# A change to a kernel

A Trainium2 kernel in Tile for eight cores. Each change is traced through the code before it is run; then its result is given, and at the end why.

## The inputs

From the reference program:

~~~python
kernel_name = 'mk_sandwich_d1_jaxref_r4_f5bb2b'
~~~

The reference program's inputs, by name, type and shape, before any split over the cores:

~~~text
L0_attn_x: bfloat16 [8, 512, 256]
L0_attn_Wqk_t: bfloat16 [256, 256]
L0_attn_Wv_t: bfloat16 [256, 256]
L0_attn_Wo_t: bfloat16 [256, 256]
L0_attn_tau_t: bfloat16 [16, 1, 1]
L0_attn_Wqk_c: bfloat16 [256, 256]
L0_attn_Wv_c: bfloat16 [256, 256]
L0_attn_Wo_c: bfloat16 [256, 256]
L0_attn_tau_c: bfloat16 [8, 1, 1]
L0_attn_ln1_w: bfloat16 [256]
L0_attn_ln1_b: bfloat16 [256]
L0_attn_ln2_w: bfloat16 [256]
L0_attn_ln2_b: bfloat16 [256]
L0_attn_gamma1: bfloat16 [256]
L0_attn_gamma2: bfloat16 [256]
L0_ffn_w_router: bfloat16 [256, 8]
L0_ffn_w1: bfloat16 [8, 256, 1024]
L0_ffn_b1: bfloat16 [8, 1024]
L0_ffn_w2: bfloat16 [8, 1024, 256]
L0_ffn_b2: bfloat16 [8, 256]
~~~

## The kernel

This version passes the check below. Parts that the changes do not touch are left out, as marked.

~~~python
import concourse.bass as bass
from concourse import mybir
from concourse.libnrt import TRN2_NUM_CORES_PER_NODE as NODE
from concourse.libnrt import PhysicalAddress, get_dma_mask_from_physical, logical_to_physical_core_id
BF = mybir.dt.bfloat16
F = mybir.dt.float32
U32 = mybir.dt.uint32
I16 = mybir.dt.int16
I32 = mybir.dt.int32
ET = mybir.EngineType
A = mybir.AluOpType
AF = mybir.ActivationFunctionType
X = mybir.AxisListType.X
EPS = 1e-5
NSB = 8
WHY = "counts of this core's 512 tokens, bounded by construction"
def phys(logical, node):
    return logical_to_physical_core_id(logical, node, trn_type="TRN2")
def mask(src, dst, node):
    return get_dma_mask_from_physical(phys(src, node), phys(dst, node))
def input_shard_spec():
    return {"L0_attn_x": (("core_a", "core_b", "hbm"), None, None)}
def kernel(tc, ins, outs):
    nc = tc.nc
    def behind(inst, prev):
        tc.add_manual_dep(inst.ins, prev.ins.name, mybir.DependencyInfo(mybir.DependencyClass.NoSync, mybir.DependencyReason.DATA))
    with tc.tile_pool(name="cp", bufs=1) as cp, tc.tile_pool(name="sp", bufs=2) as sp:
        ap_cm = tc.tile_pool(name="ap", bufs=2)
        wp = ap_cm.__enter__()
        pp_cm = tc.tile_pool(name="pp", bufs=1, space=bass.MemoryType.PSUM)
        pp = pp_cm.__enter__()
        n_ps = [0]
        def big(dt=F):
            n_ps[0] += 1
            return pp.tile([128, 1024 if dt == F else 2048], dt, name=f"big{n_ps[0]}", tag="big", bufs=2)
        def one(tag, dt=F):
            n_ps[0] += 1
            return pp.tile([128, 512 if dt == F else 1024], dt, name=f"{tag}{n_ps[0]}", tag=tag, bufs=3 if tag == "sb" else 1)
        def sm(dt=F):
            return one("sb", dt)
        x = cp.tile([128, 4, 256], BF, name="x")
# ... lines 42 to 44 left out
        rows1 = cp.tile([4, 128], BF, name="rows1")
        rows = cp.tile([84, 128], BF, name="rows")
        tau_b = cp.tile([128, 16], BF, name="tau_b")
        def loadw(name, dst):
            nc.sync.dma_start(out=dst, in_=ins[name].rearrange("(k p) e -> p k e", p=128))
        def loadrow(dst, name):
            nc.sync.dma_start(out=dst, in_=ins[name].rearrange("(k p) -> k p", p=128))
        wt = wp.tile([128, 2, 512], BF, name="wt", bufs=1)
# ... lines 53 to 57 left out
        wr = cp.tile([128, 2, 8], BF, name="wr")
        loadw("L0_ffn_w_router", wr[:])
        gam = wp.tile([128, 2, 256], BF, name="gam", bufs=1)
        nc.sync.dma_start(out=gam[:, 0, :], in_=ins["L0_attn_gamma1"][:].partition_broadcast(128))
        wo_t = wp.tile([128, 2, 264], BF, name="wo_t", bufs=1)
        loadw("L0_attn_Wo_t", wo_t[:, :, 0:256])
        nc.sync.dma_start(out=gam[:, 1, :], in_=ins["L0_attn_gamma2"][:].partition_broadcast(128))
        wo_c = wp.tile([128, 2, 264], BF, name="wo_c", bufs=1)
        loadw("L0_attn_Wo_c", wo_c[:, :, 0:256])
        tauc_b = cp.tile([128, 8], BF, name="tauc_b")
        nc.sync.dma_start(out=tauc_b[:], in_=ins["L0_attn_tau_c"].rearrange("h a b -> (a b h)").partition_broadcast(128))
# ... lines 69 to 72 left out
        wqk_c = wp.tile([128, 2, 256], BF, name="wqk_c", bufs=1)
        loadw("L0_attn_Wqk_c", wqk_c[:])
        wv_c = wp.tile([128, 2, 256], BF, name="wv_c", bufs=1)
        loadw("L0_attn_Wv_c", wv_c[:])
        w1 = cp.tile([128, 8, 2, 1024], BF, name="w1")
        w2 = cp.tile([128, 8, 8, 256], BF, name="w2")
# ... lines 79 to 81 left out
        ident = cp.tile([128, 128], BF, name="ident")
        epst = cp.tile([128, 1], F, name="epst")
        eps2 = cp.tile([128, 1], F, name="eps2")
        wrm = wp.tile([128, 512], BF, name="wrm", bufs=1)
        qA = wp.tile([128, 4, 16, 32], BF, name="qA", bufs=1)
        qB = wp.tile([128, 4, 16, 32], BF, name="qB", bufs=1)
        V = wp.tile([128, 4, 16, 17], BF, name="V", bufs=1)
        onesF = wp.tile([128, 128], F, name="onesF", bufs=1)
        cmask = wp.tile([128, 128], F, name="cmask", bufs=1)
        iota8 = cp.tile([128, 4, 8], F, name="iota8")
        utri = cp.tile([128, 128], BF, name="utri")
        onesB = cp.tile([128, 128], BF, name="onesB")
        iota1 = cp.tile([128, 512], I16, name="iota1")
        every = cp.tile([128, 8, 4, 256], BF, name="every")
        xg = cp.tile([128, 2, 2, 1024], BF, name="xg")
        yeb = [cp.tile([128, 2, 1024], BF, name=f"ye{i}") for i in range(2)]
        mv0 = cp.tile([128, 4, 2], F, name="mv0")
        r0 = cp.tile([128, 4, 1], F, name="r0")
        r1 = cp.tile([128, 4, 1], F, name="r1")
        nm1 = cp.tile([128, 4, 1], F, name="nm1")
        st16 = cp.tile([128, 16], F, name="st16")
        vec1 = cp.tile([128, 4], F, name="vec1")
        vec = cp.tile([128, 84], F, name="vec")
        xh = wp.tile([128, 4, 256], BF, name="xh", bufs=1)
        xT = wp.tile([128, 2, 512], BF, name="xT", bufs=1)
        lnT = wp.tile([128, 2, 512], BF, name="lnT", bufs=1)
        sq_ = wp.tile([128, 4, 16, 16], F, name="sq_", bufs=1)
        q2 = cp.tile([128, 4, 16], F, name="q2")
        rem = cp.tile([128, 4, 16], F, name="rem")
        aT = wp.tile([128, 4, 512], BF, name="aT", bufs=1)
        bT = wp.tile([128, 4, 512], BF, name="bT", bufs=1)
        y0h = wp.tile([128, 4, 256], BF, name="y0h", bufs=1)
        y0l = wp.tile([128, 4, 256], BF, name="y0l", bufs=1)
        Xc = cp.tile([128, 4, 8], F, name="Xc")
        XR = cp.tile([128, 4, 8], F, name="XR")
        csb = cp.tile([128, 8], F, name="csb")
        tauc = cp.tile([128, 2], F, name="tauc")
        att = wp.tile([128, 4, 256], BF, name="att", bufs=1)
        attT = wp.tile([128, 2, 512], BF, name="attT", bufs=1)
        Yb = []
        def Yv(t, n=256):
            return Yb[t // 2][:, (t % 2) * 512 : (t % 2) * 512 + n]
        def tsl(t):
            return slice(t * 128, t * 128 + 128)
        with tc.manual_schedule(engines={ET.PE, ET.DVE, ET.Activation, ET.Pool}):
            nc.scalar.preload_act_table_set("natural_log_exp_and_others")
            nc.vector.memset(wrm[:], 0.0)
            nc.gpsimd.memset(ident[:], 1.0)
            nc.gpsimd.affine_select(out=ident[:], in_=ident[:], compare_op=A.is_equal, fill=0.0, base=0,
                                    pattern=[[-1, 128]], channel_multiplier=1)
            nc.gpsimd.memset(epst[:], EPS)
            nc.gpsimd.memset(eps2[:], EPS * EPS)
            nc.vector.memset(qA[:, :, :, 16:32], 0.0)
            nc.vector.memset(qA[:, :, :, 19:22], -0.5)
            nc.vector.memset(V[:, :, :, 16:17], 1.0)
            nc.gpsimd.memset(qB[:, :, :, 16:32], 0.0)
            nc.gpsimd.memset(qB[:, :, :, 16:19], -0.5)
            scr = big()
            def warm0(n, cols=512):
                for _ in range(n):
                    nc.tensor.matmul(scr[:, 0:cols], lhsT=wrm[:, 0:128], rhs=wrm[:, 0:cols], start=True, stop=True)
            def xTt(t):
                for k in range(2):
                    nc.tensor.transpose(xps[:, k * 512 + t * 128 : k * 512 + t * 128 + 128], x[:, t, k * 128 : k * 128 + 128], ident[:])
            warm0(5)
            xps = one("sb", BF)
            sts = [sp.tile([128, 6], F, name="st", tag="st", bufs=4) for _ in range(4)]
            for t in range(5):
                if t < 4:
                    nc.vector.bn_stats(out=sts[t][:], in_=x[:, t, :])
                if t > 0:
                    nc.vector.bn_aggr(out=mv0[:, t - 1, :], in_=sts[t - 1][:])
                if t == 2:
                    nc.vector.tensor_scalar(out=st16[:], in0=tau_b[:], scalar1=-0.25, scalar2=1e-30, op0=A.mult, op1=A.max)
                if t == 3:
                    nc.vector.scalar_tensor_tensor(out=st16[:], in0=tau_b[:], scalar=0.25, in1=st16[:], op0=A.mult, op1=A.max)
            nc.scalar.activation(st16[:], st16[:], AF.Ln)
            nc.scalar.activation(st16[:], st16[:], AF.Exp, scale=0.5)
            for t in range(4):
                xTt(t)
                if t < 3:
                    warm0(1)
            nc.scalar.activation(r1[:], mv0[:, :, 1:2], AF.Ln, bias=eps2[:], scale=1.0 + EPS)
            nc.scalar.activation(r1[:], r1[:], AF.Exp, scale=-0.5)
            nc.vector.scalar_tensor_tensor(out=nm1[:], in0=mv0[:, :, 0:1], scalar=-1.0, in1=r1[:], op0=A.mult, op1=A.mult)
            vps = one("sb", BF)
            nc.tensor.transpose(vps[:, 0:4], rows1[:], ident[0:4, 0:4])
            warm0(2)
            for k in range(2):
                wv_ = wt[:, k, 0:256].rearrange("p (h d) -> p h d", d=16)
                nc.gpsimd.tensor_tensor(out=wv_, in0=wv_, in1=st16[:].unsqueeze(2).to_broadcast([128, 16, 16]), op=A.mult)
            for t in (0, 2, 3):
                nc.vector.tensor_scalar(out=xh[:, t, :], in0=x[:, t, :], scalar1=r1[:, t, :], scalar2=nm1[:, t, :],
                                        op0=A.mult, op1=A.add)
            nc.scalar.activation(xh[:, 1, :], x[:, 1, :], AF.Identity, scale=r1[:, 1, :], bias=nm1[:, 1, :])
            nc.vector.tensor_copy(out=vec1[:], in_=vps[:, 0:4])
            lps = [one("sb", BF), one("sb", BF)]
            for h in range(2):
# ... lines 180 to 184 left out
                nc.vector.tensor_scalar(out=lnT[:, 0, hs], in0=lps[h][:, 0:256], scalar1=vec1[:, 0:1],
                                        scalar2=vec1[:, 2:3], op0=A.mult, op1=A.add)
                nc.scalar.activation(lnT[:, 1, hs], lps[h][:, 256:512], AF.Identity, scale=vec1[:, 1:2],
                                     bias=vec1[:, 3:4])
# ... lines 189 to 192 left out
            def proj(ps, w, n):
                for t in range(4):
                    for k in range(2):
                        nc.tensor.matmul(ps[:, t * n : t * n + n], lhsT=lnT[:, k, t * 128 : t * 128 + 128], rhs=w[:, k, :],
                                         start=k == 0, stop=k == 1)
            pjt = {}
            def pq(g):
                return pjt[g].rearrange("p (t h d) -> p t h d", t=4, d=16)
            def projq(g):
                proj(pjt[g], wt[:, :, 64 * g : 64 * g + 64], 64)
            def hsl(g):
                return slice(4 * g, 4 * g + 4)
            def qsum(g):
                nc.vector.reduce_sum(out=q2[:, :, hsl(g)], in_=sq_[:, :, hsl(g), :], axis=X)
            def qsplit(g, n=1):
                hs = slice(4 * g, 4 * g + 4 * n)
                def col(q, i):
                    return q[:, :, hs, i : i + 1].rearrange("p t h o -> p t (h o)")
                nc.vector.tensor_copy(out=col(qA, 16), in_=q2[:, :, hs])
                nc.vector.tensor_copy(out=col(qB, 19), in_=q2[:, :, hs])
                nc.vector.tensor_tensor(out=rem[:, :, hs], in0=q2[:, :, hs], in1=col(qA, 16), op=A.subtract)
                nc.vector.tensor_tensor(out=col(qA, 17), in0=q2[:, :, hs], in1=col(qA, 16), op=A.subtract)
                nc.vector.tensor_tensor(out=col(qB, 20), in0=q2[:, :, hs], in1=col(qA, 16), op=A.subtract)
                nc.vector.tensor_tensor(out=col(qA, 18), in0=rem[:, :, hs], in1=col(qA, 17), op=A.subtract)
                nc.vector.tensor_tensor(out=col(qB, 21), in0=rem[:, :, hs], in1=col(qA, 17), op=A.subtract)
            def abT(g, act):
                ps = [one("sb", BF), one("sb", BF)]
                for j, src in enumerate((qA, qB)):
                    for t in range(4):
                        nc.tensor.transpose(ps[j][:, t * 128 : t * 128 + 128],
                                            src[:, t, 4 * g : 4 * g + 4, :].rearrange("p h d -> p (h d)"), ident[:])
                nc.vector.tensor_copy(out=aT[:, g, :], in_=ps[0][:, 0:512])
                if act:
                    nc.scalar.copy(out=bT[:, g, 256:512], in_=ps[1][:, 256:512])
                    nc.vector.tensor_copy(out=bT[:, g, 0:256], in_=ps[1][:, 0:256])
                else:
                    nc.vector.tensor_copy(out=bT[:, g, :], in_=ps[1][:, 0:512])
            for g in range(2):
                pjt[g] = one("sb")[:, 0:256]
                projq(g)
            nc.scalar.copy(out=qA[:, :, hsl(0), 0:16], in_=pq(0))
            nc.scalar.activation(sq_[:, :, hsl(0), :], qA[:, :, hsl(0), 0:16], AF.Square)
            nc.vector.tensor_copy(out=qB[:, :, hsl(0), 0:16], in_=pq(0))
            vp = big()
            proj(vp, wt[:, :, 256:512], 256)
            pj = one("sa")
            for g in (2, 3):
                pjt[g] = pj[:, 256 * (g - 2) : 256 * (g - 2) + 256]
                projq(g)
            nc.vector.tensor_copy(out=qA[:, :, hsl(1), 0:16], in_=pq(1))
            qsum(0)
            qsplit(0)
            for t in range(4):
                nc.scalar.copy(out=V[:, t, :, 0:16], in_=vp[:, t * 256 : t * 256 + 256].rearrange("p (h d) -> p h d", d=16))
            nc.scalar.activation(r0[:], mv0[:, :, 1:2], AF.Ln, bias=epst[:])
            nc.scalar.activation(r0[:], r0[:], AF.Exp, scale=-0.5)
            warm0(2)
            abT(0, True)
            for g in (2, 3):
                nc.vector.tensor_copy(out=qA[:, :, hsl(g), 0:16], in_=pq(g))
            nc.gpsimd.memset(onesB[:], 1.0)
            def sqp(g):
                nc.gpsimd.tensor_tensor(out=sq_[:, :, hsl(g), :], in0=qA[:, :, hsl(g), 0:16], in1=qA[:, :, hsl(g), 0:16], op=A.mult)
            sqp(1)
            for k in range(2):
                nc.gpsimd.tensor_tensor(out=wo_t[:, k, 0:256], in0=wo_t[:, k, 0:256], in1=gam[:, 0, :], op=A.mult)
            sqp(2)
            sqp(3)
            for k in range(2):
                nc.gpsimd.tensor_tensor(out=wo_c[:, k, 0:256], in0=wo_c[:, k, 0:256], in1=gam[:, 1, :], op=A.mult)
            NU = 24
            PS, E = {}, {}
            def S(u):
                pr_, n = divmod(u, 3)
                g = pr_ // 2
                ps = big()
                PS[u] = ps
                for i in range(2):
                    p = 32 * (2 * (pr_ % 2) + i)
                    for jb, o, c0 in (((2, 0, 256),), ((0, 0, 0),), ((1, 0, 128), (3, 384, 384)))[n]:
                        w = 512 - c0
                        nc.tensor.matmul(ps[:, 512 * i + o : 512 * i + o + w], lhsT=aT[p : p + 32, g, jb * 128 : jb * 128 + 128],
                                         rhs=bT[p : p + 32, g, c0:512], start=True, stop=True)
            def ex(u):
                w = 512 if u % 3 else 256
                E[u] = wp.tile([128, 2, w], BF, name="E", tag=f"E{w}", bufs=6 if u % 3 else 3)
                nc.scalar.activation(E[u][:], PS[u][:].rearrange("p (i n) -> p i n", i=2)[:, :, 0:w], AF.Exp, scale=2.0)
            def up(pr_, i, jb, ib):
                n, o = ((1, 128 * ib), (2, 128 * ib - 128), (0, 128 * ib - 256), (2, 384))[jb]
                return E[3 * pr_ + n][:, i, o : o + 128]
            lowb = {}
            def T(u):
                pr_, n = divmod(u, 3)
                blocks = [(i, a, b) for i in range(2) for a, b in (((2, 3),), ((0, 1), (0, 2), (0, 3)), ((1, 2), (1, 3)))[n]]
                ps = one("sb", BF)
                w = len(blocks) * 128
                Lt = wp.tile([128, w], BF, name="Lt", tag=f"L{w}", bufs=3)
                for q, (i, a, b) in enumerate(blocks):
                    nc.tensor.transpose(ps[:, q * 128 : q * 128 + 128], up(pr_, i, a, b), ident[:])
                    lowb[pr_, i, b, a] = Lt[:, q * 128 : q * 128 + 128]
                nc.vector.tensor_copy(out=Lt[:], in_=ps[:, 0:w])
            avt = {}
            def AV(pr_):
                g, hp = divmod(pr_, 2)
                if hp == 0:
                    avt[g] = one("sa")
                avv = avt[g][:, 0:272].rearrange("p (t h d) -> p t h d", t=4, h=4)
                for i in range(2):
                    for ib in range(4):
                        for jb in range(4):
                            e = up(pr_, i, jb, ib) if jb <= ib else lowb[pr_, i, jb, ib]
                            nc.tensor.matmul(avv[:, ib, 2 * hp + i, :], lhsT=e, rhs=V[:, jb, 2 * pr_ + i, :],
                                             start=jb == 0, stop=jb == 3)
                av = avv[:, :, 2 * hp : 2 * hp + 2, :]
                rc = wp.tile([128, 4, 2, 1], F, name="rc", tag="rc")
                nc.vector.reciprocal(out=rc[:], in_=av[:, :, :, 16:17])
                c0 = g * 64 + hp * 32
                nc.vector.tensor_tensor(out=att[:, :, c0 : c0 + 32].rearrange("p t (h d) -> p t h d", h=2),
                                        in0=av[:, :, :, 0:16], in1=rc[:].to_broadcast([128, 4, 2, 16]), op=A.mult)
            def attT_(k):
                ps = one("sb", BF)
                for t in range(4):
                    nc.tensor.transpose(ps[:, tsl(t)], att[:, t, k * 128 : k * 128 + 128], ident[:])
                if k == 0:
                    nc.vector.tensor_copy(out=attT[:, 0, :], in_=ps[:, 0:512])
                else:
                    nc.vector.tensor_copy(out=attT[:, k, 0:256], in_=ps[:, 0:256])
                    nc.scalar.copy(out=attT[:, k, 256:512], in_=ps[:, 256:512])
            def ypre(h):
                Yb.append(big())
                for t in (2 * h, 2 * h + 1):
                    nc.tensor.matmul(Yv(t), lhsT=ident[:], rhs=y0h[:, t, :], start=True, stop=False, skip_group_check=True)
                    nc.tensor.matmul(Yv(t), lhsT=ident[:], rhs=y0l[:, t, :], start=False, stop=False, skip_group_check=True)
                    nc.tensor.matmul(Yv(t, 264), lhsT=attT[:, 0, tsl(t)], rhs=wo_t[:, 0, :], start=False, stop=False, skip_group_check=True)
            def chain(g, n=1):
                for q in range(g, g + n):
                    nc.vector.tensor_copy(out=qB[:, :, hsl(q), 0:16], in_=qA[:, :, hsl(q), 0:16])
                    qsum(q)
                qsplit(g, n)
            def residual():
                y0 = sq_[:].rearrange("p t h d -> p t (h d)")
                for t in range(4):
                    nc.vector.tensor_scalar(out=y0[:, t, :], in0=x[:, t, :], scalar1=mv0[:, t, 0:1], scalar2=r0[:, t, :],
                                            op0=A.subtract, op1=A.mult)
                    nc.gpsimd.tensor_copy(out=y0h[:, t, :], in_=y0[:, t, :])
                    nc.gpsimd.tensor_tensor(out=y0l[:, t, :], in0=y0[:, t, :], in1=y0h[:, t, :], op=A.subtract)
            def router():
                ps = one("sb")
                for t in range(4):
                    for k in range(2):
                        nc.tensor.matmul(ps[:, t * 8 : t * 8 + 8], lhsT=xT[:, k, t * 128 : t * 128 + 128], rhs=wr[:, k, :],
                                         start=k == 0, stop=k == 1)
                for k in range(2):
                    nc.tensor.matmul(ps[:, 32:40], lhsT=onesB[:], rhs=wr[:, k, :], start=k == 0, stop=k == 1)
                nc.vector.tensor_copy(out=csb[:], in_=ps[:, 32:40])
                for t in range(4):
                    nc.vector.tensor_scalar(out=XR[:, t, :], in0=csb[:], scalar1=mv0[:, t, 0:1], scalar2=None, op0=A.mult)
                nc.vector.tensor_tensor(out=Xc[:].rearrange("p t e -> p (t e)"), in0=ps[:, 0:32],
                                        in1=XR[:].rearrange("p t e -> p (t e)"), op=A.subtract)
                nc.vector.tensor_tensor(out=XR[:], in0=Xc[:], in1=r0[:].to_broadcast([128, 4, 8]), op=A.mult)
            def wext(w, n):
                wT = wp.tile([128, 2, 256], BF, name="wT", tag="wT")
                ps = one("sb", BF)
                for k in range(2):
                    for j in range(2):
                        nc.tensor.transpose(ps[:, j * 256 + k * 128 : j * 256 + k * 128 + 128], w[:, k, j * 128 : j * 128 + 128], ident[:])
                nc.vector.tensor_copy(out=wT[:].rearrange("p j d -> p (j d)"), in_=ps[:, 0:512])
                return wT
            def wext2(w, wT):
                ps = one("sb")
                for k in range(2):
                    for j in range(2):
                        nc.tensor.matmul(ps[:, k * 8 : k * 8 + 8], lhsT=wT[:, j, k * 128 : k * 128 + 128], rhs=wr[:, j, :],
                                         start=j == 0, stop=j == 1)
                nc.vector.tensor_copy(out=w[:, :, 256:264], in_=ps[:, 0:16].rearrange("p (k e) -> p k e", e=8))
            wTs = {}
            def consts1():
                for hh in range(4):
                    nc.vector.tensor_scalar(out=tauc[32 * hh : 32 * hh + 32, :], in0=tauc_b[32 * hh : 32 * hh + 32, hh:8:4],
                                            scalar1=2.0 * 512.0 ** -0.5, scalar2=None, op0=A.mult)
                nc.gpsimd.memset(onesF[:], 1.0)
                nc.gpsimd.memset(cmask[:], -1e30)
                for hh in range(4):
                    nc.gpsimd.memset(cmask[32 * hh : 32 * hh + 32, 32 * hh : 32 * hh + 32], 0.0)
                for e in range(8):
                    nc.gpsimd.memset(iota8[:, :, e : e + 1], float(e))
                nc.gpsimd.memset(utri[:], 1.0)
                nc.gpsimd.affine_select(out=utri[:], in_=utri[:], compare_op=A.is_gt, fill=0.0, base=0,
                                        pattern=[[1, 128]], channel_multiplier=-1)
                nc.gpsimd.iota(iota1[:], pattern=[[1, 512]], base=0, channel_multiplier=0)
                for i in range(2):
                    nc.gpsimd.memset(yeb[i][:], 0.0)
                nc.gpsimd.memset(xg[:, :, :, 512:1024], 0.0)
            def vecs():
                ps = one("sb", BF)
                nc.tensor.transpose(ps[:, 0:84], rows[:], ident[0:84, 0:84])
                nc.vector.tensor_copy(out=vec[:], in_=ps[:, 0:84])
            side = {
                1: [router],
                2: [lambda: abT(1, False)],
                3: [lambda: chain(2, 2)],
                5: [lambda: wTs.update(t=wext(wo_t, "t"))],
                6: [lambda: wext2(wo_t, wTs["t"]), residual],
                8: [lambda: abT(2, False)],
                11: [lambda: wTs.update(c=wext(wo_c, "c")), consts1],
                12: [lambda: wext2(wo_c, wTs["c"]), vecs],
                14: [lambda: abT(3, False)],
                17: [lambda: attT_(0)],
            }
            S(0)
            S(1)
            ex(0)
            chain(1)
            avq = []
            for u in range(NU):
                if u + 2 < NU:
                    S(u + 2)
                if u + 1 < NU:
                    ex(u + 1)
                T(u)
                if avq:
                    AV(avq.pop())
                if u % 3 == 2:
                    avq.append(u // 3)
                for f in side.get(u, ()):
                    f()
            ypre(0)
            ypre(1)
            for a in avq:
                AV(a)
            attT_(1)
        def lntiles(name):
            return (cp.tile([128, 4, 2], F, name="mv" + name), cp.tile([128, 4, 1], F, name="r" + name),
                    cp.tile([128, 4, 1], F, name="nm" + name))
        def bn(src, mv, t):
            st = sp.tile([128, 6], F, name="st", tag="st", bufs=4)
            nc.vector.bn_stats(out=st[:], in_=src)
            nc.vector.bn_aggr(out=mv[:, t, :], in_=st[:])
        def rs(h, r, var, scale=1.0):
            hs = slice(2 * h, 2 * h + 2)
            nc.scalar.activation(r[:, hs, :], var[:, hs, :], AF.Ln, bias=epst[:], scale=scale)
            nc.scalar.activation(r[:, hs, :], r[:, hs, :], AF.Exp, scale=-0.5)
        def neg(h, nmr, mean, r):
            hs = slice(2 * h, 2 * h + 2)
            nc.vector.scalar_tensor_tensor(out=nmr[:, hs, :], in0=mean[:, hs, :], scalar=-1.0, in1=r[:, hs, :], op0=A.mult, op1=A.mult)
        gbw = one("sb")
        def warm(n, cols=512):
            for _ in range(n):
                nc.tensor.matmul(gbw[:, 0:cols], lhsT=ident[:], rhs=wt[:, 0, 0:cols], start=True, stop=True, skip_group_check=True)
        lcT = wp.tile([128, 2, 512], BF, name="lcT", bufs=1)
        qc = wp.tile([128, 4, 256], BF, name="qc", bufs=1)
        GI = wp.tile([128, 2, 128], F, name="GI", bufs=1)
        vT = wp.tile([128, 2, 512], BF, name="vT", bufs=1)
        L = wp.tile([128, 2, 128], F, name="L", bufs=1)
        nmx = cp.tile([128, 2], F, name="nmx")
        Pc = wp.tile([128, 2, 128], BF, name="Pc", bufs=1)
        den = cp.tile([128, 2], F, name="den")
        PW = wp.tile([128, 2, 264], BF, name="PW", bufs=1)
        mv2, r2, nm2 = lntiles("2")
        mv3, r3, nm3 = lntiles("3")
        _, r4, nm4 = lntiles("4")
        lgs = wp.tile([128, 4, 8], F, name="lgs", bufs=1)
        mc = wp.tile([128, 4, 8], F, name="mc", bufs=1)
        mx = cp.tile([128, 4, 8], F, name="mx")
        mi = cp.tile([128, 4, 8], U32, name="mi")
        x1 = cp.tile([128, 4, 256], F, name="x1")
        zh = cp.tile([128, 4, 256], BF, name="zh")
        ss = cp.tile([128, 4, 2, 2, 8], BF, name="ss")
        sf = cp.tile([128, 4, 2, 8], F, name="sf")
        mif = cp.tile([128, 4, 2], F, name="mif")
        nmc = cp.tile([128, 4, 1], F, name="nmc")
        v4 = cp.tile([128, 4, 1], F, name="v4")
        pr = cp.tile([128, 4, 8], F, name="pr")
        ps_ = cp.tile([128, 4, 1], F, name="ps_")
        gw = cp.tile([128, 4, 2], F, name="gw")
        cnti = cp.tile([1, 32], I32, name="cnti")
        cntf = cp.tile([1, 32], F, name="cntf")
        gg = cp.tile([128, 4, 2], F, name="gg")
        sq = ss[:].rearrange("p t a j e -> p t a (j e)")
        def regs(lo, engines, mn, mx_):
            return nc.values_load_multi_w_load_instructions(cnti[0:1, lo : lo + 8], engines=engines, min_val=mn, max_val=mx_,
                                                            skip_runtime_bounds_check_because=WHY)[1]
        shp = {}
        def shapes(key, eng, et):
            vals = regs(8, [et], 1, 512)
            shp[key] = [eng.shape_register(e) for e in range(8)]
            for e0 in range(0, 8, 4):
                eng.move_shape(shp[key][e0 : e0 + 4], [[(1, vals[e])] for e in range(e0, e0 + 4)])
        ALL = {ET.PE, ET.DVE, ET.Activation}
        with tc.manual_schedule(engines=ALL):
            for t in range(4):
                nc.tensor.matmul(Yv(t, 264), lhsT=attT[:, 1, tsl(t)], rhs=wo_t[:, 1, :], start=False, stop=True, skip_group_check=True)
            warm(6)
            bn(Yv(0), mv2, 0)
# ... lines 487 to 492 left out
            def norm2(t):
                if t % 2 == 0:
                    nc.vector.tensor_scalar(out=xh[:, t, :], in0=Yv(t), scalar1=mv2[:, t, 0:1], scalar2=r2[:, t, :],
                                            op0=A.subtract, op1=A.mult)
                else:
                    nc.scalar.activation(xh[:, t, :], Yv(t), AF.Identity, scale=r2[:, t, :], bias=nm2[:, t, :])
                for k in range(2):
                    o = k * 256 + t % 2 * 128
                    nc.tensor.transpose(tpp[t // 2][:, o : o + 128], xh[:, t, k * 128 : k * 128 + 128], ident[:])
            def evac2(h):
                nc.vector.tensor_scalar(out=lcT[:, 0, h * 256 : h * 256 + 256], in0=tpp[h][:, 0:256], scalar1=vec[:, 64:65],
                                        scalar2=vec[:, 66:67], op0=A.mult, op1=A.add)
                nc.scalar.activation(lcT[:, 1, h * 256 : h * 256 + 256], tpp[h][:, 256:512], AF.Identity, scale=vec[:, 65:66],
                                     bias=vec[:, 67:68])
            def qk2(h):
                qps = sm()
                for i in range(2):
                    for k in range(2):
                        nc.tensor.matmul(qps[:, i * 256 : i * 256 + 256], lhsT=lcT[:, k, tsl(2 * h + i)], rhs=wqk_c[:, k, :],
                                         start=k == 0, stop=k == 1)
                nc.vector.tensor_copy(out=qc[:, 2 * h, :], in_=qps[:, 0:256])
                nc.scalar.copy(out=qc[:, 2 * h + 1, :], in_=qps[:, 256:512])
# ... lines 515 to 531 left out
            nc.vector.scalar_tensor_tensor(out=GI[:], in0=gps.rearrange("p (m c) -> p m c", m=2), scalar=-0.5,
                                           in1=ident[:].unsqueeze(1).to_broadcast([128, 2, 128]), op0=A.mult, op1=A.mult)
            vps = [sm(), sm()]
            for m in range(2):
# ... lines 536 to 538 left out
                if m == 0:
                    nc.tensor.matmul(gps, lhsT=onesF[:], rhs=GI[:].rearrange("p m c -> p (m c)"), start=False, stop=True,
                                     skip_group_check=True)
            warm(6)
            for m in range(2):
                nc.vector.scalar_tensor_tensor(out=L[:, m, :], in0=gps[:, tsl(m)], scalar=tauc[:, m : m + 1], in1=cmask[:],
                                               op0=A.mult, op1=A.add)
                nc.vector.tensor_reduce(out=nmx[:, m : m + 1], in_=L[:, m, :], axis=X, op=A.max, negate=True)
                nc.scalar.activation(Pc[:, m, :], L[:, m, :], AF.Exp, bias=nmx[:, m : m + 1], accum_out=den[:, m : m + 1])
            for m in range(2):
                nc.vector.reciprocal(out=den[:, m : m + 1], in_=den[:, m : m + 1])
                nc.vector.tensor_scalar(out=Pc[:, m, :], in0=Pc[:, m, :], scalar1=den[:, m : m + 1], scalar2=None, op0=A.mult)
                ps = sm()
                nc.tensor.matmul(ps[:, 0:264], lhsT=Pc[:, m, :], rhs=wo_c[:, m, :], start=True, stop=True)
                if m == 0:
                    nc.scalar.copy(out=PW[:, m, :], in_=ps[:, 0:264])
# ... lines 555 to 558 left out
            for m in range(2):
                for t in range(4):
                    nc.tensor.matmul(Yv(t, 264), lhsT=vT[:, m, tsl(t)], rhs=PW[:, m, :], start=False, stop=m == 1, skip_group_check=True)
            warm(13)
            sqd = wp.tile([128, 256], F, name="sqd", bufs=1)
            def x1u(t):
                nc.vector.scalar_tensor_tensor(out=x1[:, t, :], in0=Yv(t), scalar=r3[:, t, :], in1=x[:, t, :], op0=A.mult, op1=A.add)
            def sq4(t):
                nc.scalar.activation(sqd[:], x1[:, t, :], AF.Square, bias=nmc[:, t, :], accum_out=v4[:, t, :])
            def zh_(t):
                nc.scalar.activation(zh[:, t, :], x1[:, t, :], AF.Identity, scale=r4[:, t, :], bias=nm4[:, t, :])
            def half4(h):
                hs = slice(2 * h, 2 * h + 2)
                neg(h, nm3, mv3[:, :, 0:1], r3)
                nc.vector.tensor_tensor(out=nmc[:, hs, :], in0=nm3[:, hs, :], in1=mv0[:, hs, 0:1], op=A.subtract)
            def nm4_(h):
                hs = slice(2 * h, 2 * h + 2)
                nc.vector.tensor_tensor(out=nm4[:, hs, :], in0=nmc[:, hs, :], in1=r4[:, hs, :], op=A.mult)
            bn(Yv(0), mv3, 0)
            bn(Yv(1), mv3, 1)
# ... lines 579 to 587 left out
            rs(0, r4, v4, 1.0 / 256)
            nc.vector.tensor_tensor(out=mc[:], in0=mv3[:, :, 0:1].to_broadcast([128, 4, 8]),
                                    in1=csb[:].unsqueeze(1).to_broadcast([128, 4, 8]), op=A.mult)
            nc.vector.tensor_tensor(out=mc[:], in0=XR[:], in1=mc[:], op=A.subtract)
            for h in range(2):
                hs = slice(2 * h, 2 * h + 2)
                ext = Yb[h][:].rearrange("p (t n) -> p t n", t=2)[:, :, 256:264]
                nc.vector.tensor_tensor(out=mc[:, hs, :], in0=ext, in1=mc[:, hs, :], op=A.add)
            nc.vector.tensor_tensor(out=mc[:], in0=mc[:], in1=r3[:].to_broadcast([128, 4, 8]), op=A.mult)
            nc.vector.tensor_tensor(out=lgs[:], in0=mc[:], in1=Xc[:], op=A.add)
            half4(1)
            for t in range(4):
# ... lines 600 to 606 left out
            nc.vector.tensor_copy(out=mif[:], in_=mi[:, :, 0:2])
            ib = mif[:].unsqueeze(3).to_broadcast([128, 4, 2, 8])
            iota8b = iota8[:].unsqueeze(2).to_broadcast([128, 4, 2, 8])
            nc.vector.tensor_tensor(out=ss[:, :, 0, :, :], in0=iota8b, in1=ib, op=A.is_equal)
            nc.vector.tensor_tensor(out=ss[:, :, 1, :, :], in0=iota8b, in1=ib, op=A.is_gt)
            pos = sm()
            pv = pos[:, 0:64].rearrange("p (t a) -> p t a", t=4)
            nc.tensor.matmul(pv, lhsT=utri[:], rhs=sq[:, :, 0, :], start=True, stop=False, skip_group_check=True)
            for i in range(1, 4):
                nc.tensor.matmul(pv[:, i:4, :], lhsT=onesB[:], rhs=sq[:, 0 : 4 - i, 0, :], start=False, stop=False, skip_group_check=True)
            for i in range(4):
                nc.tensor.matmul(pv, lhsT=onesB[:], rhs=sq[:, i, 1, :].unsqueeze(1).to_broadcast([128, 4, 16]), start=False, stop=i == 3,
                                 skip_group_check=True)
            pos2 = sm()
# ... lines 621 to 626 left out
            rs(1, r4, v4, 1.0 / 256)
            nc.vector.tensor_tensor(out=sf[:].rearrange("p t j e -> p t (j e)"), in0=pv, in1=sq[:, :, 0, :], op=A.mult)
            nc.vector.reduce_sum(out=gg[:], in_=sf[:], axis=X)
            P = cp.tile([128, 2, 4, 512], BF, name="P", bufs=1)
            def P_(j, t):
                nc.vector.tensor_scalar(out=P[:, j, t, :], in0=iota1[:], scalar1=gg[:, t, j : j + 1], scalar2=None, op0=A.is_equal)
            for t in range(4):
                P_(0, t)
# ... lines 635 to 638 left out
            nc.vector.tensor_tensor(out=cnti[:, 8:16], in0=cntf[:, 0:8], in1=cntf[:, 8:16], op=A.add)
            nc.vector.tensor_scalar(out=cnti[:, 8:16], in0=cnti[:, 8:16], scalar1=1.0, scalar2=None, op0=A.max)
            nc.vector.tensor_copy(out=cnti[:, 0:8], in_=cntf[:, 0:8])
            nc.vector.tensor_copy(out=cnti[:, 16:32], in_=cntf[:, 16:32])
            nc.vector.tensor_tensor(out=pr[:], in0=mx[:], in1=mx[:, :, 0:1].to_broadcast([128, 4, 8]), op=A.subtract)
            nc.vector.tensor_tensor(out=pr[:], in0=pr[:], in1=r4[:].to_broadcast([128, 4, 8]), op=A.mult)
            last_exp = nc.scalar.activation(pr[:], pr[:], AF.Exp)
            P_(1, 0)
# ... lines 647 to 653 left out
            gh = cp.tile([128, 4, 2, 2], BF, name="gh")
            nc.scalar.preload_act_table_set("gelu_apprx_tanh_and_others")
            shapes("act", nc.scalar, ET.Activation)
        pp_cm.__exit__(None, None, None)
        ap_cm.__exit__(None, None, None)
        ap_cm = tc.tile_pool(name="fw", bufs=2, reuse_waits="tile")
        wp = ap_cm.__enter__()
        pp_cm = tc.tile_pool(name="fp", bufs=1, space=bass.MemoryType.PSUM, reuse_waits="tile")
        fp = pp_cm.__enter__()
        def ft(tag, bufs, dt=F):
            n_ps[0] += 1
            return fp.tile([128, 512 if dt == F else 1024], dt, name=f"f{n_ps[0]}", tag=tag, bufs=bufs)
        with tc.manual_schedule(engines=ALL):
            xes = {}
            def takeA(e):
                xes[e] = wp.tile([128, 2, 1024], BF, name="xe", tag="xe", bufs=3)
                nc.vector.tensor_copy(out=xes[e][:, :, 0:512], in_=xg[:, :, 0, bass.ds(sA[e], 512)])
            def takeB(e):
                nc.vector.tensor_copy(out=xes[e][:, :, bass.ds(cA[e], 512)], in_=xg[:, :, 1, bass.ds(sB[e], 512)])
            def take(e):
                takeA(e)
                takeB(e)
# ... lines 676 to 697 left out
        PT = wp.tile([128, NSB, 512], BF, name="PTs", bufs=1)
        yS = wp.tile([128, 2, 2, 1024], BF, name="yS", bufs=1)
        hTs, ypss = {}, {}
        def ffn1(e, m):
            if m == 0:
                hTs[e] = wp.tile([128, 8, 512], BF, name="hT", tag="hT", bufs=2)
            pe, ac = shp["pe"][e], shp["act"][e]
            ps = ft("h", 4)
            for k in range(2):
                nc.tensor.matmul(ps[:].shape_from_register(pe), lhsT=w1[:, e, k, m * 128 : m * 128 + 128],
                                 rhs=xes[e][:, k, 0:512].shape_from_register(pe), start=k == 0, stop=k == 1)
            return nc.scalar.activation(hTs[e][:, m, :].shape_from_register(ac), ps[:].shape_from_register(ac), AF.Gelu_apprx_tanh,
                                        bias=vec[:, e * 8 + m : e * 8 + m + 1])
        def ffn2(e, k, ms):
            if 0 in ms:
                ypss[e, k] = ft("y", 2)
            yps, pe, dv = ypss[e, k], shp["pe"][e], shp["dve"][e]
            for m in ms:
                nc.tensor.matmul(yps[:].shape_from_register(pe), lhsT=w2[:, e, m, k * 128 : k * 128 + 128],
                                 rhs=hTs[e][:, m, :].shape_from_register(pe), start=m == 0, stop=m == 7)
            if 7 in ms:
                nc.vector.tensor_scalar(out=yeb[e % 2][:, k, 0:512].shape_from_register(dv), in0=yps[:].shape_from_register(dv),
                                        scalar1=vec[:, 68 + e * 2 + k : 69 + e * 2 + k], scalar2=None, op0=A.add)
        def give(e, k0, k1):
            nc.vector.tensor_copy(out=yS[:, k0:k1, 0, bass.ds(sA[e], 512)], in_=yeb[e % 2][:, k0:k1, 0:512])
            nc.vector.tensor_copy(out=yS[:, k0:k1, 1, bass.ds(sB[e], 512)], in_=yeb[e % 2][:, k0:k1, bass.ds(cA[e], 512)])
        def pt(q):
            nc.vector.tensor_copy(out=PT[:, 2 * q : 2 * q + 2, :].rearrange("p s n -> p (s n)"), in_=ptp[q][:])
        wsl = wp.tile([128, NSB], F, name="wsl", bufs=1)
        ysb = wp.tile([128, NSB, 256], BF, name="ysb", bufs=1)
        mv5, r5, nm5 = lntiles("5")
        mine = wp.tile([128, 4, 256], BF, name="mine", bufs=1)
        f5 = wp.tile([128, 4, 256], F, name="f5", bufs=1)
        with tc.manual_schedule(engines=ALL):
# ... lines 732 to 736 left out
            pt(2)
            nc.vector.tensor_tensor(out=gw[:], in0=pr[:, :, 0:2], in1=ps_[:].to_broadcast([128, 4, 2]), op=A.mult)
            nc.vector.tensor_copy(out=gh[:, :, :, 0], in_=gw[:])
            nc.vector.tensor_tensor(out=gh[:, :, :, 1], in0=gw[:], in1=gh[:, :, :, 0], op=A.subtract)
            take(1)
            pt(3)
            for t in range(4):
                nc.gpsimd.tensor_scalar(out=x1[:, t, :], in0=x1[:, t, :], scalar1=nm3[:, t, :], scalar2=None, op0=A.add)
            for m in range(8):
                ffn1(0, m)
# ... lines 747 to 769 left out
            for sb in range(NSB):
                src, w_ = tps[sb // 2][:, sb % 2 * 256 : sb % 2 * 256 + 256], wsl[:, sb : sb + 1]
                if sb // 2 % 2 == 0:
                    nc.vector.tensor_scalar(out=ysb[:, sb, :], in0=src, scalar1=w_, scalar2=None, op0=A.mult)
                else:
                    nc.scalar.activation(ysb[:, sb, :], src, AF.Copy, scale=w_)
# ... lines 776 to 783 left out
            def bn5(t):
                sts[t] = sp.tile([128, 6], F, name="st", tag="st", bufs=4)
                nc.vector.bn_stats(out=sts[t][:], in_=opss[t][:, 0:256])
            def ag5(t):
                nc.vector.bn_aggr(out=mv5[:, t, :], in_=sts[t][:])
                behind(nc.scalar.activation(r5[:, t, :], mv5[:, t, 1:2], AF.Ln, bias=epst[:]), lnexp)
                nc.scalar.activation(r5[:, t, :], r5[:, t, :], AF.Exp, scale=-0.5)
            def st5(t):
                bn5(t)
                ag5(t)
            def sub5(t):
                nc.vector.tensor_scalar(out=f5[:, t, :], in0=opss[t][:, 0:256], scalar1=mv5[:, t, 0:1], scalar2=None, op0=A.subtract)
            def out5(t):
                nc.vector.scalar_tensor_tensor(out=mine[:, t, :], in0=f5[:, t, :], scalar=r5[:, t, :], in1=x1[:, t, :], op0=A.mult, op1=A.add)
            st5(0)
            sub5(0)
# ... lines 800 to 809 left out
        with tc.collective(replica_groups=[list(range(8))], shared_outs=[every[:]], sems=4) as cc:
            cc.wait_entry_barrier(synchronizes=[every[:]])
            for arm in tc.SwitchCoreId([ET.Pool, ET.SP], n=2 * NODE):
# ... lines 813 to 815 left out
                for t in range(4):
# ... lines 817 to 823 left out
                    nc.sync.dma_start(out=o[:, 1:8, :], in_=every[:, 1:8, t, :])
        pp_cm.__exit__(None, None, None)
        ap_cm.__exit__(None, None, None)
~~~

## The check

Each version is built for the chip and then run in the instruction-level simulator with its race detector on. The run must end, and the outputs must be finite and agree with the reference within bounds. A version can fail by a data race, a semaphore race, a deadlock, NaN or inf, wrong values, a read of memory that it has not written, or a refusal by the build. The simulator fills memory that was never written with NaN and refuses most reads of bytes that still belong to an earlier tile. Tile gives a tile its slot at its first write; tiles of one tag take their slots in the order in which the code first writes them, while other ready work may be reordered; a deadlock over slots is found when the kernel is built.

## Change 1, to the kernel above

~~~diff
--- before.py
+++ after.py
@@ -248,16 +248,12 @@
             nc.scalar.activation(r0[:], r0[:], AF.Exp, scale=-0.5)
             warm0(2)
             abT(0, True)
-            for g in (2, 3):
-                nc.vector.tensor_copy(out=qA[:, :, hsl(g), 0:16], in_=pq(g))
             nc.gpsimd.memset(onesB[:], 1.0)
             def sqp(g):
                 nc.gpsimd.tensor_tensor(out=sq_[:, :, hsl(g), :], in0=qA[:, :, hsl(g), 0:16], in1=qA[:, :, hsl(g), 0:16], op=A.mult)
             sqp(1)
             for k in range(2):
                 nc.gpsimd.tensor_tensor(out=wo_t[:, k, 0:256], in0=wo_t[:, k, 0:256], in1=gam[:, 0, :], op=A.mult)
-            sqp(2)
-            sqp(3)
             for k in range(2):
                 nc.gpsimd.tensor_tensor(out=wo_c[:, k, 0:256], in0=wo_c[:, k, 0:256], in1=gam[:, 1, :], op=A.mult)
             NU = 24
@@ -297,8 +293,8 @@
                 if hp == 0:
                     avt[g] = one("sa")
                 avv = avt[g][:, 0:272].rearrange("p (t h d) -> p t h d", t=4, h=4)
-                for i in range(2):
-                    for ib in range(4):
+                for ib in (0, 2, 3, 1):
+                    for i in range(2):
                         for jb in range(4):
                             e = up(pr_, i, jb, ib) if jb <= ib else lowb[pr_, i, jb, ib]
                             nc.tensor.matmul(avv[:, ib, 2 * hp + i, :], lhsT=e, rhs=V[:, jb, 2 * pr_ + i, :],
@@ -324,15 +320,18 @@
                     nc.tensor.matmul(Yv(t), lhsT=ident[:], rhs=y0h[:, t, :], start=True, stop=False, skip_group_check=True)
                     nc.tensor.matmul(Yv(t), lhsT=ident[:], rhs=y0l[:, t, :], start=False, stop=False, skip_group_check=True)
                     nc.tensor.matmul(Yv(t, 264), lhsT=attT[:, 0, tsl(t)], rhs=wo_t[:, 0, :], start=False, stop=False, skip_group_check=True)
-            def chain(g, n=1):
-                for q in range(g, g + n):
-                    nc.vector.tensor_copy(out=qB[:, :, hsl(q), 0:16], in_=qA[:, :, hsl(q), 0:16])
-                    qsum(q)
-                qsplit(g, n)
+            def chain(g):
+                nc.vector.tensor_copy(out=qB[:, :, hsl(g), 0:16], in_=qA[:, :, hsl(g), 0:16])
+                qsum(g)
+                qsplit(g)
+            def qnat(g):
+                nc.vector.tensor_copy(out=qA[:, :, hsl(g), 0:16], in_=pq(g))
+                sqp(g)
+                nc.gpsimd.tensor_copy(out=qB[:, :, hsl(g), 0:16], in_=qA[:, :, hsl(g), 0:16])
             def residual():
                 y0 = sq_[:].rearrange("p t h d -> p t (h d)")
                 for t in range(4):
-                    nc.vector.tensor_scalar(out=y0[:, t, :], in0=x[:, t, :], scalar1=mv0[:, t, 0:1], scalar2=r0[:, t, :],
+                    nc.gpsimd.tensor_scalar(out=y0[:, t, :], in0=x[:, t, :], scalar1=mv0[:, t, 0:1], scalar2=r0[:, t, :],
                                             op0=A.subtract, op1=A.mult)
                     nc.gpsimd.tensor_copy(out=y0h[:, t, :], in_=y0[:, t, :])
                     nc.gpsimd.tensor_tensor(out=y0l[:, t, :], in0=y0[:, t, :], in1=y0h[:, t, :], op=A.subtract)
@@ -344,12 +343,12 @@
                                          start=k == 0, stop=k == 1)
                 for k in range(2):
                     nc.tensor.matmul(ps[:, 32:40], lhsT=onesB[:], rhs=wr[:, k, :], start=k == 0, stop=k == 1)
+                nc.vector.tensor_copy(out=Xc[:].rearrange("p t e -> p (t e)"), in_=ps[:, 0:32])
                 nc.vector.tensor_copy(out=csb[:], in_=ps[:, 32:40])
                 for t in range(4):
-                    nc.vector.tensor_scalar(out=XR[:, t, :], in0=csb[:], scalar1=mv0[:, t, 0:1], scalar2=None, op0=A.mult)
-                nc.vector.tensor_tensor(out=Xc[:].rearrange("p t e -> p (t e)"), in0=ps[:, 0:32],
-                                        in1=XR[:].rearrange("p t e -> p (t e)"), op=A.subtract)
-                nc.vector.tensor_tensor(out=XR[:], in0=Xc[:], in1=r0[:].to_broadcast([128, 4, 8]), op=A.mult)
+                    nc.gpsimd.tensor_scalar(out=XR[:, t, :], in0=csb[:], scalar1=mv0[:, t, 0:1], scalar2=None, op0=A.mult)
+                nc.gpsimd.tensor_tensor(out=Xc[:], in0=Xc[:], in1=XR[:], op=A.subtract)
+                nc.gpsimd.tensor_tensor(out=XR[:], in0=Xc[:], in1=r0[:].to_broadcast([128, 4, 8]), op=A.mult)
             def wext(w, n):
                 wT = wp.tile([128, 2, 256], BF, name="wT", tag="wT")
                 ps = one("sb", BF)
@@ -388,16 +387,20 @@
                 nc.tensor.transpose(ps[:, 0:84], rows[:], ident[0:84, 0:84])
                 nc.vector.tensor_copy(out=vec[:], in_=ps[:, 0:84])
             side = {
-                1: [router],
+                0: [router, lambda: qnat(2)],
+                1: [lambda: qnat(3)],
                 2: [lambda: abT(1, False)],
-                3: [lambda: chain(2, 2)],
-                5: [lambda: wTs.update(t=wext(wo_t, "t"))],
-                6: [lambda: wext2(wo_t, wTs["t"]), residual],
-                8: [lambda: abT(2, False)],
-                11: [lambda: wTs.update(c=wext(wo_c, "c")), consts1],
-                12: [lambda: wext2(wo_c, wTs["c"]), vecs],
-                14: [lambda: abT(3, False)],
+                4: [lambda: qsum(2)],
+                5: [lambda: qsum(3)],
+                6: [lambda: qsplit(2, 2), residual],
+                7: [lambda: abT(2, False)],
+                9: [lambda: wTs.update(t=wext(wo_t, "t"))],
+                10: [lambda: wext2(wo_t, wTs["t"]), consts1],
+                12: [lambda: abT(3, False)],
+                14: [lambda: wTs.update(c=wext(wo_c, "c"))],
+                15: [lambda: wext2(wo_c, wTs["c"]), vecs],
                 17: [lambda: attT_(0)],
+                22: [lambda: ypre(0)],
             }
             S(0)
             S(1)
@@ -416,10 +419,8 @@
                     avq.append(u // 3)
                 for f in side.get(u, ()):
                     f()
-            ypre(0)
+            AV(avq.pop())
             ypre(1)
-            for a in avq:
-                AV(a)
             attT_(1)
         def lntiles(name):
             return (cp.tile([128, 4, 2], F, name="mv" + name), cp.tile([128, 4, 1], F, name="r" + name),
~~~

### Trace

1. The diff, hunk by hunk.
 - Hunk 1: drops the early DVE copies `qA <- pq(2), pq(3)` and the Pool calls `sqp(2)`, `sqp(3)`. Buffers: `qA`, `sq_`, and the `sa` bank behind `pj`.
 - Hunk 2: the `AV` loops become `ib in (0, 2, 3, 1)` outside, `i` inside. Bank `sa`.
 - Hunk 3: `chain` takes one group. The new `qnat(g)` holds the DVE copy to `qA`, `sqp(g)`, and a Pool copy `qA` to `qB`. The first op of `residual` moves from DVE to Pool.
 - Hunk 4: `router` evacuates `Xc` and `csb` on DVE, then computes `XR` and `Xc` on Pool.
 - Hunk 5: the `side` table is re-timed, with `ypre(0)` at 22.
 - Hunk 6: after the loop come `AV(avq.pop())` and then `ypre(1)`.

2. Tag `sa` has bufs=1. `pj` is written by `projq(2)` and `projq(3)` and is now read inside the loop. Can `avt[0] = one("sa")` be written before those reads are issued? `avq` gets pair 0 at u=2, and `AV(0)` runs at u=3. `qnat(2)` is at u=0 and `qnat(3)` at u=1. Both readers stand ahead of the new tile's first write on every queue, so the slot release is no cycle.

3. `qA` and `qB` columns 0:16 by group:
 - Groups 0 and 1 are filled in `qA` by the unchanged copies.
 - `qB` group 0 is filled early; `qB` group 1 by `chain(1)`, which runs before the loop. `chain(1)` needs `sq_` group 1 from `sqp(1)`, which is kept.
 - Groups 2 and 3 get `qA` by DVE, then `sq_` and `qB` by Pool, at u=0 and u=1.
 - `qsum(2)` at u=4 and `qsum(3)` at u=5 fill `q2[:, :, 8:16]`.
 - `qsplit(2, 2)` at u=6 covers heads 8 to 15 and writes columns 16 to 21 of the two tiles.
 - `abT(2)` at u=7 and `abT(3)` at u=12 read all 32 columns. Columns 22 to 31 come from the opening memsets.
 Nothing is read before its write.

4. Do the transposes precede their scores? `S(u)` uses group `(u // 3) // 2`. Group 1 starts at `S(6)`, issued at u=4, after `abT(1)` at u=2. Group 2 starts at `S(12)`, issued at u=10, after u=7. Group 3 starts at `S(18)`, issued at u=16, after u=12. Each has room.

5. `sq_` is reused as `y0` by `residual` at u=6. Its last older readers are `qsum(2)` at u=4 and `qsum(3)` at u=5, both DVE. Pool now overwrites after a DVE read, a cross-engine hazard through one named tile that Tile tracks and covers with a semaphore. Later in the queue `y0h` and `y0l` read `y0` on Pool. The Trainium skill warns that consecutive Pool instructions are no barrier between cores when partitions cross; here each op stays in its own partitions, and Tile tracks the tile as well.

6. Is every new Pool operand legal? GPSIMD cannot touch PSUM.
 - `qnat`: the PSUM reader is `nc.vector.tensor_copy(... in_=pq(g))`; both Pool ops see only `qA`, `qB` and `sq_`.
 - `router`: `ps` is read by DVE alone; Pool sees `csb`, `mv0`, `Xc`, `XR` and `r0`, all in `cp`.
 - `residual`: `x`, `mv0`, `r0`, `sq_`. The two pointer scalars are both F, so they share a dtype.
 - Shapes: `Xc` and `XR` are [128, 4, 8] and `r0` broadcasts from [128, 4, 1]. The `qB` copy has the three free dims that `sqp` uses.

7. `router` at u=0 needs `onesB`, `wr`, `xT`, `mv0`, `r0`. `onesB` is memset on Pool before `sqp(1)`, and `r0` is made before `abT(0, True)`. The writer of `xT` is in left-out lines, placed before the loop if the omitted block after `lps` holds it; the printed lines do not show it. Arithmetic: `Xc = ps - csb*mean`, then `XR = Xc*r0`, the same values as before, with `Xc` copied to F first. The in-place subtract names the same elements.

8. `AV` order. Each (ib, i) still runs jb 0 to 3 contiguously with `start=jb == 0`. A `start` clears bits over the whole bank on the written quadrants, which would hurt only an open group. No two groups are open together, and finished data stays, so hp=0 columns survive hp=1. `lowb[pr_, i, jb, ib]` is filled by the three `T` calls of the pair, all earlier than its `AV`; this holds for any ib order.

9. `big` has bufs=2, and the end of the loop is the tight place. At u=21 `S(23)` and `ex(22)` are issued. At u=22 there is no `S`; `ex(23)` and `T(22)` are issued, then `ypre(0)` calls `big()`, which takes the slot of `PS[22]`. Is its reader already issued? `ex(22)` was, at u=21. At the end `ypre(1)` takes the slot of `PS[23]`, read by `ex(23)` at u=22. `Yb` receives half 0, then half 1, so `Yv` indexing holds.

10. Inputs of `ypre(0)`: `y0h` and `y0l` from u=6, `wo_t[:, :, 256:264]` from `wext2` at u=10, `attT[:, 0]` from u=17. `attT_(0)` needs att columns 0:128, pairs 0 to 3; `AV(3)` runs at u=12. T(23) and `AV(7)` after it use `sb` and `sa`, so the open groups in `Yb[0]` keep their bits.

11. `avq`: `AV(6)` pops at u=21, pair 7 is appended at u=23, and the single `AV(avq.pop())` finds exactly that one. `attT_(1)` follows it.

12. Other moved calls. `wext(wo_t)` at u=9 and `wext(wo_c)` at u=14 follow the Pool scalings. `consts1` at u=10 and `vecs` at u=15 precede their later consumers. `abT` holds two of three `sb` slots and drains both before the next tile. E512 with six slots holds at most units 3p+1, 3p+2 and 3p+4 when `AV(p)` is issued.

13. No fault was followed to an end. The riskiest new access is the early `big()` of `ypre(0)` while `PS[23]` is still live; `ex(22)`, issued at u=21, frees its slot. Second is the late read of `pj`, closed by `AV(0)` at u=3. The forecast is a pass; the residue of doubt lies in the left-out lines and in the build's view of the new Pool ops.

Verdict before the run: it passes the check (chance of passing: 88 in 100).

### Result

The version passed the check.

## Why change 1 passed

A near version deadlocked:

~~~text
concourse.bass_interp.DeadlockException: Deadlock detected!
Tile sa25_457 (needed by I-458, InstMatmult from kernel.py::300) is waiting for a slot of tag 'sa' of pool 'pp' (bufs=1); all of that tag's slots are held by sa9_303.
If the tiles on a line above must be live at the same time, raise bufs= for their tag or give some of them another tag.
Core 0, ins I-459, InstMatmult from kernel.py::300 deadlocked waiting for instruction I-458, InstMatmult from kernel.py::300 to start in instruction I-459
Core 0, ins I-460, InstMatmult from kernel.py::300 deadlocked waiting for instruction I-459, InstMatmult from kernel.py::300 to start in instruction I-460
[cut]
~~~

From that version to this one:

~~~diff
--- before.py
+++ after.py
@@ -388,8 +388,7 @@
                 nc.vector.tensor_copy(out=vec[:], in_=ps[:, 0:84])
             side = {
-                0: [router],
-                1: [lambda: qnat(2)],
+                0: [router, lambda: qnat(2)],
+                1: [lambda: qnat(3)],
                 2: [lambda: abT(1, False)],
-                3: [lambda: qnat(3)],
                 4: [lambda: qsum(2)],
                 5: [lambda: qsum(3)],
~~~

The place that the near version broke is tag `sa`, which has bufs=1. `pj = one("sa")` holds the projections of groups 2 and 3, and the change moves their DVE reads, `in_=pq(g)`, into the loop. `avt[g] = one("sa")` takes the same slot at the first `AV`. Pair 0 is appended at u=2, after the pop test, so `AV(0)` runs at u=3, and within a trip `AV` precedes the `side` calls. The passing table keeps both readers earlier: `0: [router, lambda: qnat(2)]` and `1: [lambda: qnat(3)]`.

The near version had `3: [lambda: qnat(3)]`, written after `AV(0)` in the same trip. The message says `sa25_457` waits for a slot held by `sa9_303`. Counting the printed `n_ps` calls gives `pj` as 9 and `avt[0]` as 25; both counts assume that the left-out lines make no PSUM tile. The slot needs the `qnat(3)` copy. That copy likely stands in DVE order behind `AV(0)`'s reciprocal, which needs the matmuls that wait for the slot.

The rule comes from the check's text: tiles of one tag are first written in code order. The message shows the slot still held by `sa9_303`, and here `pj` holds it until its last reader is done.

On a chip. No chip run of this version is shown, and a pass in the simulator leaves that open.

The trace in hindsight. The forecast was right, and step 2 decided it: `qnat(3)` at u=1 precedes `AV(0)` at u=3. Step 3 is false where it says `qsplit(2, 2)` "writes columns 16 to 21 of the two tiles": it writes 16 to 18 of `qA` and 19 to 21 of `qB`, while the other three columns of each keep the opening -0.5. Step 13 ranks `ypre(0)` first and `pj` second; the near run shows that the `pj` reads were a tight place. Step 7 rested on left-out lines for the writer of `xT`. The pass settles that doubt, and the doubt about the build's acceptance of the new Pool operands, for the build and the simulator only.

To carry over. When reads of a PSUM tile in a bufs=1 tag are moved into a loop whose engine order `tc.manual_schedule` fixes, check that the last one is written before the call that first writes the tag's next tile, including the order of calls within one trip.
